# A change to a kernel

A Trainium2 kernel in Tile. Each change is traced through the code before it is run; then its result is given, and at the end why.

## The reference

~~~python
import numpy as np
import jax
import jax.numpy as jnp
def _softmax(x, axis=-1):
    return jax.nn.softmax(x, axis=axis)
def _gelu(x):
    return jax.nn.gelu(x, approximate=True)
def _silu(x):
    return jax.nn.silu(x)
def _sigmoid(x):
    return jax.nn.sigmoid(x)
def _layernorm(x, axis=-1, eps=1e-05):
    m = jnp.mean(x, axis=axis, keepdims=True)
    v = jnp.var(x, axis=axis, keepdims=True)
    return (x - m) / jnp.sqrt(v + eps)
def _scatter_add(tgt, idx, src, axis=0):
    return tgt.at[idx].add(src)
def _segment_sum(src, seg, n):
    return jax.ops.segment_sum(src, seg, n)
kernel_name = 'mk_gnn_ffn_d1_gnn_r8_8e7c6c'
def setup_inputs(seed: int=0):
    np.random.seed(seed)
    _w = jnp.asarray
    def _rec_inputs():
        import jax
        import jax.numpy as jnp
        _gk = jax.random.key(seed)
        x = -0.0002117 + 1 * jax.random.normal(jax.random.fold_in(_gk, 1), (6250, 256), jnp.float32)
        src = jax.random.randint(jax.random.fold_in(_gk, 2), (100000,), 0, 6250, jnp.int32)
        dst = jnp.minimum((6250 * jax.random.uniform(jax.random.fold_in(_gk, 3), (100000,)) ** 2.0).astype(jnp.int32), 49999)
        _o = jnp.argsort(dst, stable=True)
        src = src[_o]
        dst = dst[_o]
        edge_attr_2 = jax.random.uniform(jax.random.fold_in(_gk, 11), (100000, 2), jnp.float32, 0.0, 1)
        return (x, src, dst, edge_attr_2)
    x, src, dst, edge_attr_2 = _rec_inputs()
    def _L0_gnn_setup():
        import jax, jax.numpy as jnp
        import numpy as np
        N_NODES = 12500
        N_EDGES = 200000
        IN_FEATS = 256
        OUT_FEATS = 64
        NUM_HEADS = 4
        key = jax.random.key(seed)
        k_h, k_adj, k_dir, k_wf, k_wr, k_af = jax.random.split(key, 6)
        h = jax.random.normal(k_h, (N_NODES, IN_FEATS), dtype=jnp.float32)
        adj = jax.random.randint(k_adj, (2, N_EDGES), 0, N_NODES, dtype=jnp.int64)
        bit = jax.random.randint(k_dir, (N_EDGES,), 0, 2).astype(jnp.float32)
        direction = jnp.stack([bit, 1.0 - bit], axis=1)
        s_w = float(np.sqrt(6.0 / (IN_FEATS + OUT_FEATS)))
        s_a = float(np.sqrt(6.0 / (NUM_HEADS + OUT_FEATS)))
        W_forward = jax.random.uniform(k_wf, (OUT_FEATS, IN_FEATS), jnp.float32, -s_w, s_w)
        W_reverse = jax.random.uniform(k_wr, (OUT_FEATS, IN_FEATS), jnp.float32, -s_w, s_w)
        attn_forward = jax.random.uniform(k_af, (1, NUM_HEADS, OUT_FEATS), jnp.float32, -s_a, s_a)
        return {'h': h, 'adj': adj, 'direction': direction, 'W_forward': W_forward, 'W_reverse': W_reverse, 'attn_forward': attn_forward}
    _L0_gnn_all = _L0_gnn_setup()
    _L0_gnn_in = {k: v for k, v in _L0_gnn_all.items() if k in ('W_forward', 'W_reverse', 'attn_forward')}
    del _L0_gnn_all
    def _L0_ffn_setup():
        import math
        import jax, jax.numpy as jnp
        import numpy as np
        CAPACITY_FACTOR = 1.25
        key = jax.random.key(seed)
        ks = jax.random.split(key, 5)
        B, L, D, F, E = (8, 1024, 256, 1024, 8)
        h = jax.random.normal(ks[0], (B, L, D), dtype=jnp.float32)
        gate_w = jax.random.normal(ks[1], (D, E), dtype=jnp.float32) * 0.02
        gate_b = jnp.zeros((E,), dtype=jnp.float32)
        w1 = jax.random.normal(ks[2], (E, D, F), dtype=jnp.float32) * (1.0 / math.sqrt(D))
        b1 = jnp.zeros((E, F), dtype=jnp.float32)
        w2 = jax.random.normal(ks[3], (E, F, D), dtype=jnp.float32) * (1.0 / math.sqrt(F))
        b2 = jnp.zeros((E, D), dtype=jnp.float32)
        return {'h': h, 'gate_w': gate_w, 'gate_b': gate_b, 'w1': w1, 'b1': b1, 'w2': w2, 'b2': b2}
    _L0_ffn_all = _L0_ffn_setup()
    _L0_ffn_in = {k: v for k, v in _L0_ffn_all.items() if k in ('gate_w', 'gate_b', 'w1', 'b1', 'w2', 'b2')}
    del _L0_ffn_all
    return {'x': x, 'src': src, 'dst': dst, 'edge_attr_2': edge_attr_2, 'L0_gnn_W_forward': _L0_gnn_in['W_forward'], 'L0_gnn_W_reverse': _L0_gnn_in['W_reverse'], 'L0_gnn_attn_forward': _L0_gnn_in['attn_forward'], 'L0_ffn_gate_w': _L0_ffn_in['gate_w'], 'L0_ffn_gate_b': _L0_ffn_in['gate_b'], 'L0_ffn_w1': _L0_ffn_in['w1'], 'L0_ffn_b1': _L0_ffn_in['b1'], 'L0_ffn_w2': _L0_ffn_in['w2'], 'L0_ffn_b2': _L0_ffn_in['b2']}
def reference(x, src, dst, edge_attr_2, L0_gnn_W_forward, L0_gnn_W_reverse, L0_gnn_attn_forward, L0_ffn_gate_w, L0_ffn_gate_b, L0_ffn_w1, L0_ffn_b1, L0_ffn_w2, L0_ffn_b2):
    import jax
    import jax.numpy as jnp
    def _L0_gnn_ref(h, adj, direction, W_forward, W_reverse, attn_forward):
        import jax, jax.numpy as jnp
        import numpy as np
        N_NODES = 12500
        N_EDGES = 200000
        IN_FEATS = 256
        OUT_FEATS = 64
        NUM_HEADS = 4
        N = h.shape[0]
        H = attn_forward.shape[1]
        h_fwd = h @ W_forward.T
        h_rev = h @ W_reverse.T
        src, dst = (adj[0], adj[1])
        messages = h_fwd[src] * direction[:, 0:1] + h_rev[src] * direction[:, 1:2]
        scores = jnp.einsum('ef,hf->eh', messages, attn_forward[0])
        scores = jax.nn.leaky_relu(scores, negative_slope=0.2)
        exp_scores = jnp.exp(scores - scores.max(axis=0, keepdims=True))
        sum_exp = jax.ops.segment_sum(exp_scores, dst, num_segments=N)
        norm = exp_scores / (sum_exp[dst] + 1e-10)
        outs = [jax.ops.segment_sum(messages * norm[:, hd:hd + 1], dst, num_segments=N) for hd in range(H)]
        out = jnp.stack(outs, axis=1)
        return out.reshape(N, -1)
    def _L0_ffn_ref(h, gate_w, gate_b, w1, b1, w2, b2):
        import math
        import jax, jax.numpy as jnp
        import numpy as np
        CAPACITY_FACTOR = 1.25
        B, L, D = h.shape
        E = gate_w.shape[1]
        T = B * L
        C = max(1, math.ceil(CAPACITY_FACTOR * T / E))
        x = h.reshape(T, D)
        logits = x @ gate_w + gate_b
        probs = jax.nn.softmax(logits, axis=-1)
        idx = jnp.argmax(probs, axis=-1)
        prb = jnp.take_along_axis(probs, idx[:, None], axis=1)[:, 0]
        one_hot = jax.nn.one_hot(idx, E, dtype=jnp.float32)
        pos = (jnp.cumsum(one_hot, axis=0) * one_hot).sum(-1).astype(jnp.int32) - 1
        kept = pos < C
        pos_safe = jnp.where(kept, pos, C)
        buf = jnp.zeros((E, C, D), dtype=h.dtype).at[idx, pos_safe].set(x, mode='drop')
        hmid = jax.nn.relu(jnp.einsum('ecd,edf->ecf', buf, w1) + b1[:, None, :])
        ybuf = jnp.einsum('ecf,efd->ecd', hmid, w2) + b2[:, None, :]
        pos_g = jnp.minimum(pos, C - 1)
        y_tok = ybuf[idx, pos_g] * (prb * kept)[:, None]
        y = y_tok.reshape(B, L, D)
        y = jnp.nan_to_num(y, nan=0.0, posinf=10000.0, neginf=-10000.0)
        return y
    edge_index = jnp.stack([src, dst])
    x = x + _L0_gnn_ref(_layernorm(x, axis=-1), edge_index, edge_attr_2, L0_gnn_W_forward, L0_gnn_W_reverse, L0_gnn_attn_forward)
    x = x + _L0_ffn_ref(_layernorm(x, axis=-1)[None], L0_ffn_gate_w, L0_ffn_gate_b, L0_ffn_w1, L0_ffn_b1, L0_ffn_w2, L0_ffn_b2)[0]
    return x
~~~

## The kernel

This version passes the check below. Parts that the changes do not touch are left out, as marked.

~~~python
from contextlib import ExitStack
import concourse.bass as bass
import concourse.tile as tile
from concourse import mybir
from concourse._compat import with_exitstack
from concourse.masks import make_identity
F32 = mybir.dt.float32
I32 = mybir.dt.int32
AF = mybir.ActivationFunctionType
OP = mybir.AluOpType
AX = mybir.AxisListType
# ... lines 12 to 18 stand in the diff
    src: bass.AP,
    dst: bass.AP,
    edge_attr: bass.AP,
    w_fwd: bass.AP,
    w_rev: bass.AP,
    attn: bass.AP,
    gate_w: bass.AP,
    gate_b: bass.AP,
    w1: bass.AP,
    b1: bass.AP,
    w2: bass.AP,
    b2: bass.AP,
    out: bass.AP,
):
    nc = tc.nc
    N, D = x.shape
    NE = src.shape[0]
    _, H, O = attn.shape
    E, _, FF = w1.shape
    DC, FC = D // P, FF // P
    EPS = 1e-5
    CAP = max(1, -((-5 * N) // (4 * E)))
    CH = 7
    NT = -(-N // P)
    NCK = NT // CH
    assert NT == NCK * CH
    LAST = N - (NT - 1) * P
    EC = -(-NE // P)
    PAD0 = NE - (P - 1) * EC
    G = 8
    groups = [(j, min(j + G, EC)) for j in range(0, EC, G)]
    NG = len(groups)
    KEEP = 34
    MS = O + H
    ROW = 2 * MS
    ACC = H * O + H
    NTAB = 4
    TROWS = -(-(N + P + 1) // P) * P
    TRASH = N
    NSLOT = E * CAP
    const = ctx.enter_context(tc.tile_pool(name="const", bufs=1))
    wpool = ctx.enter_context(tc.tile_pool(name="wexp", bufs=2))
    dram = ctx.enter_context(tc.tile_pool(name="dram", bufs=1, space=bass.MemoryType.DRAM))
    ident = const.tile([P, P], F32, name="ident")
    make_identity(nc, ident)
    before = const.tile([P, P], F32, name="before")
    nc.gpsimd.memset(before, 1.0)
    nc.gpsimd.affine_select(out=before, in_=before, compare_op=OP.is_gt, fill=0.0, base=0,
                            pattern=[[-1, P]], channel_multiplier=1)
    upto = const.tile([P, P], F32, name="upto")
    nc.gpsimd.memset(upto, 1.0)
    nc.gpsimd.affine_select(out=upto, in_=upto, compare_op=OP.is_ge, fill=0.0, base=0,
                            pattern=[[1, P]], channel_multiplier=-1)
    ones = const.tile([P, P], F32, name="ones")
    nc.vector.memset(ones, 1.0)
    eps_t = const.tile([P, 1], F32, name="eps_t")
    nc.vector.memset(eps_t, EPS)
    zeros = const.tile([P, 1024], F32, name="zeros")
# ... lines 77 to 79 left out
    nc.gpsimd.affine_select(out=big, in_=big, compare_op=OP.is_gt, fill=-1e30, base=P - 1,
                            pattern=[[0, 1]], channel_multiplier=-1)
    node_tab = dram.tile([N, ROW], F32, name="node_tab")
    tabs = [dram.tile([TROWS, ACC], F32, name=f"tab{k}") for k in range(NTAB)]
    buf = dram.tile([NSLOT + NT * P, D], F32, name="buf")
    ybuf = dram.tile([NSLOT + 1, D], F32, name="ybuf")
# ... lines 86 to 88 left out
        flat = t[0:rows, :].rearrange("r c -> (r c)").rearrange("(p n) -> p n", p=P)
# ... lines 90 to 92 left out
    def load_nodes(t, c):
        r0 = c * CH * P
        if c < NCK - 1:
            nc.sync.dma_start(t, x[r0:r0 + CH * P, :].rearrange("(n p) d -> p n d", p=P))
            return
        nc.vector.memset(t[96:P, CH - 1, :], 0.0)
        r1 = (NT - 1) * P
        nc.sync.dma_start(t[:, :CH - 1, :], x[r0:r1, :].rearrange("(n p) d -> p n d", p=P))
        nc.sync.dma_start(t[:LAST, CH - 1, :], x[r1:N, :])
    def store_nodes(to, t, c):
        r0 = c * CH * P
        if c < NCK - 1:
            nc.sync.dma_start(to[r0:r0 + CH * P, :].rearrange("(n p) d -> p n d", p=P), t)
            return
        r1 = (NT - 1) * P
        nc.sync.dma_start(to[r0:r1, :].rearrange("(n p) d -> p n d", p=P), t[:, :CH - 1, :])
        nc.sync.dma_start(to[r1:N, :], t[:LAST, CH - 1, :])
    def layernorm(pool, h, t):
        st = pool.tile([P, CH, nc.vector.BN_STATS_DIM], F32, name="ln_st")
        mv = pool.tile([P, CH, nc.vector.BN_AGGR_DIM], F32, name="ln_mv")
        for n in range(CH):
            nc.vector.bn_stats(st[:, n, :], t[:, n, :])
            nc.vector.bn_aggr(mv[:, n, :], st[:, n, :])
        sd = pool.tile([P, CH], F32, name="ln_sd")
        nc.scalar.activation(sd, mv[:, :, 1], AF.Sqrt, bias=eps_t)
        rs = pool.tile([P, CH], F32, name="ln_rs")
        nc.vector.reciprocal(rs, sd)
        for n in range(CH):
            nc.vector.tensor_scalar(h[:, n, :], t[:, n, :], mv[:, n, 0:1], rs[:, n:n + 1],
                                    op0=OP.subtract, op1=OP.mult)
    def transpose_rows(psum, pool, h, n, copy):
        pt = psum.tile([P, DC, P], F32, name="pt")
        for d in range(DC):
            nc.tensor.transpose(pt[:, d, :], h[:, n, d * P:(d + 1) * P], ident)
        ht = pool.tile([P, DC, P], F32, name="ht", bufs=4)
        copy(ht, pt)
        return ht
    with tc.tile_pool(name="p1", bufs=2) as p1, \
            tc.tile_pool(name="ps1", bufs=2, space=bass.MemoryType.PSUM) as ps1:
        wcat = p1.tile([P, DC, ROW], F32, name="wcat", bufs=1)
        an = p1.tile([H, O], F32, name="an", bufs=1)
        nc.sync.dma_start(an, attn[0])
        pa = ps1.tile([O, H], F32, name="pw", bufs=2)
        nc.tensor.transpose(pa, an, ident[:H, :H])
        at = p1.tile([O, H], F32, name="at", bufs=1)
        nc.vector.tensor_copy(at, pa)
        for k, w in enumerate((w_fwd, w_rev)):
            wn = p1.tile([O, D], F32, name="wn")
            nc.sync.dma_start(wn, w)
            for d in range(DC):
                pw = ps1.tile([P, O], F32, name="pw", bufs=2)
                nc.tensor.transpose(pw, wn[:, d * P:(d + 1) * P], ident[:O, :O])
                nc.vector.tensor_copy(wcat[:, d, k * MS:k * MS + O], pw)
                pv = ps1.tile([P, H], F32, name="pw", bufs=2)
# ... lines 147 to 149 left out
            xt = p1.tile([P, CH, D], F32, name="xt", bufs=3)
# ... lines 151 to 153 left out
            nt = p1.tile([P, CH, ROW], F32, name="nt")
            for n in range(CH):
                ht = transpose_rows(ps1, p1, h, n, nc.scalar.copy)
                pn = ps1.tile([P, ROW], F32, name="pn")
# ... lines 158 to 165 left out
    edges = ctx.enter_context(ExitStack())
    ep = edges.enter_context(tc.tile_pool(name="edges", bufs=1))
    srci = ep.tile([P, EC], I32, name="srci")
    dsti = ep.tile([P, EC], I32, name="dsti")
    ea = ep.tile([P, EC, 2], F32, name="ea")
# ... lines 171 to 184 left out
    dstf = ep.tile([P, EC], F32, name="dstf")
    nc.vector.tensor_copy(dstf, dsti)
    tri = ep.tile([P, 1], I32, name="tri")
    nc.gpsimd.iota(tri, pattern=[[0, 1]], base=TRASH, channel_multiplier=1)
# ... lines 189 to 192 left out
    sc = ep.tile([P, EC, H], F32, name="sc")
    gmax = ep.tile([P, NG, H], F32, name="gmax")
    kept_m = [ep.tile([P, G, O], F32, name=f"msg{g}") for g in range(KEEP)]
    far_m = [dram.tile([P, G, O], F32, name=f"far{g}") for g in range(KEEP, NG)]
    with tc.tile_pool(name="p2", bufs=4) as p2:
        for g, (j0, j1) in enumerate(groups):
            n = j1 - j0
            gt = p2.tile([P, G, ROW], F32, name="gt")
# ... lines 201 to 218 left out
    with tc.tile_pool(name="p3", bufs=2) as p3, \
            tc.tile_pool(name="ps3", bufs=2, space=bass.MemoryType.PSUM) as ps3:
        pmax = p3.tile([P, H], F32, name="pmax", bufs=1)
        nc.vector.tensor_reduce(pmax, gmax.rearrange("p g h -> p h g"), AX.X, OP.max)
        pm = ps3.tile([P, H, P], F32, name="pd")
        for hd in range(H):
# ... lines 225 to 265 left out
                pv = ps3.tile([P, ACC], F32, name="pv", bufs=4)
# ... lines 267 to 274 left out
    late = ctx.enter_context(tc.tile_pool(name="late", bufs=1))
    x2 = [late.tile([P, CH, D], F32, name=f"x2_{c}") for c in range(NCK)]
    weight = late.tile([P, NT], F32, name="weight")
    to_get = late.tile([P, NT], I32, name="to_get")
    to_put = late.tile([P, NT], I32, name="to_put")
    carry = late.tile([P, E], F32, name="carry")
    nc.vector.memset(carry, 0.0)
    gw = late.tile([P, DC, E], F32, name="gw")
    nc.sync.dma_start(gw, gate_w.rearrange("(c p) e -> p c e", p=P))
    gb = late.tile([P, E], F32, name="gb")
    nc.sync.dma_start(gb, bass.AP(tensor=gate_b.tensor, offset=gate_b.offset, ap=[[0, P], [1, E]]))
    ii = late.tile([P, NT], I32, name="ii")
    nc.gpsimd.iota(ii[:, :E], pattern=[[-1, E]], base=E, channel_multiplier=0)
    rank = late.tile([P, E], F32, name="rank")
    nc.vector.tensor_copy(rank, ii[:, :E])
    base = late.tile([P, E], F32, name="base")
    nc.vector.tensor_scalar(base, rank, -float(CAP), float(CAP * E), op0=OP.mult, op1=OP.add)
    ij = late.tile([P, NT], I32, name="ij")
    nc.gpsimd.iota(ij, pattern=[[P, NT]], base=NSLOT, channel_multiplier=1)
    own = late.tile([P, NT], F32, name="own")
    nc.vector.tensor_copy(own, ij)
    valid = late.tile([P, NT], F32, name="valid")
    nc.vector.tensor_scalar(valid, own, float(NSLOT + N), None, op0=OP.is_lt)
    puts = []
    with tc.tile_pool(name="p4", bufs=2) as p4, \
            tc.tile_pool(name="ps4", bufs=2, space=bass.MemoryType.PSUM) as ps4:
# ... lines 301 to 312 left out
            den = p4.tile([P, CH, H], F32, name="den")
# ... lines 314 to 318 left out
            h = p4.tile([P, CH, D], F32, name="h2", bufs=3)
            layernorm(p4, h, x2[c])
            lg = p4.tile([P, CH, E], F32, name="lg")
            for n in range(CH):
                ht = transpose_rows(ps4, p4, h, n, nc.scalar.copy)
                pl = ps4.tile([P, E], F32, name="pl")
# ... lines 325 to 327 left out
            def wide(a):
                return a.unsqueeze(2).to_broadcast([P, CH, E])
            def every(a):
                return a.unsqueeze(1).to_broadcast([P, CH, E])
            top = p4.tile([P, CH], F32, name="top")
            nc.vector.tensor_reduce(top, lg, AX.X, OP.max)
            hot = p4.tile([P, CH, E], F32, name="hot")
            nc.vector.tensor_tensor(hot, lg, wide(top), OP.is_equal)
            nc.vector.tensor_mul(hot, hot, every(rank))
            first = p4.tile([P, CH], F32, name="first")
# ... lines 338 to 340 left out
            ex = p4.tile([P, CH, E], F32, name="ex")
            nc.scalar.activation(ex, lg, AF.Exp)
            prob = p4.tile([P, CH], F32, name="prob")
            nc.vector.tensor_reduce(prob, ex, AX.X, OP.add)
            nc.vector.reciprocal(prob, prob)
            pre = ps4.tile([P, 2, CH, E], F32, name="pre")
            nc.tensor.matmul(pre[:, 0], upto, hot, start=True, stop=True)
            nc.tensor.matmul(pre[:, 1], ones, hot, start=True, stop=True)
            cum = p4.tile([P, CH, E], F32, name="cum")
# ... lines 350 to 354 left out
            pos = p4.tile([P, CH], F32, name="pos")
            nc.vector.tensor_reduce(pos, cum, AX.X, OP.add)
            nc.vector.tensor_mul(ex, hot, every(base))
            slot = p4.tile([P, CH], F32, name="slot")
            nc.vector.tensor_reduce(slot, ex, AX.X, OP.add)
            nc.vector.scalar_tensor_tensor(slot, pos, -1.0, slot, op0=OP.add, op1=OP.add)
            has = p4.tile([P, CH], F32, name="has")
# ... lines 362 to 364 left out
            tmp = p4.tile([P, CH], F32, name="tmp")
# ... lines 366 to 378 left out
    with tc.tile_pool(name="p5", bufs=2) as p5, \
            tc.tile_pool(name="ps5", bufs=2, space=bass.MemoryType.PSUM) as ps5:
        b1n = p5.tile([E * FC, P], F32, name="b1n", bufs=1)
        nc.sync.dma_start(b1n, b1.rearrange("e (c p) -> (e c) p", p=P))
        pb = ps5.tile([P, E * FC], F32, name="pt5")
        nc.tensor.transpose(pb, b1n, ident[:E * FC, :E * FC])
        b1t = p5.tile([P, E * FC], F32, name="b1t", bufs=1)
        nc.vector.tensor_copy(b1t, pb)
        b2b = p5.tile([P, E, D], F32, name="b2b", bufs=1)
        nc.sync.dma_start(b2b, bass.AP(tensor=b2.tensor, offset=b2.offset, ap=[[0, P], [D, E], [1, D]]))
        half = -(-CAP // 2)
        spans = [(0, half), (half, CAP)]
        rows = [(r, min(r + P, CAP)) for r in range(0, CAP, P)]
        for e in range(E):
            w1t = wpool.tile([P, DC, FF], F32, name="w1t")
            nc.sync.dma_start(w1t, w1[e].rearrange("(c p) f -> p c f", p=P))
            w2t = wpool.tile([P, FC, D], F32, name="w2t")
            nc.sync.dma_start(w2t, w2[e].rearrange("(c p) d -> p c d", p=P))
            xT = p5.tile([P, DC, CAP], F32, name="xT")
            for q in range(0, len(rows), 2):
                pt = ps5.tile([P, DC, 2 * P], F32, name="pt5")
                for i, (a, b) in enumerate(rows[q:q + 2]):
                    xe = p5.tile([P, D], F32, name="xe", bufs=8)
                    nc.scalar.dma_start(xe[:b - a, :], buf[e * CAP + a:e * CAP + b, :])
                    for d in range(DC):
                        nc.tensor.transpose(pt[:, d, i * P:i * P + b - a],
                                            xe[:b - a, d * P:(d + 1) * P], ident[:b - a, :b - a])
                a0, b0 = rows[q][0], rows[min(q + 1, len(rows) - 1)][1]
                nc.vector.tensor_copy(xT[:, :, a0:b0], pt[:, :, :b0 - a0])
            hid = []
            for f in range(FC):
                hf = p5.tile([P, CAP], F32, name="hf", bufs=12)
                for a, b in spans:
                    ph = ps5.tile([P, half], F32, name="ph", bufs=3)
                    for d in range(DC):
                        nc.tensor.matmul(ph[:, :b - a], w1t[:, d, f * P:(f + 1) * P], xT[:, d, a:b],
                                         start=(d == 0), stop=(d == DC - 1))
                    nc.scalar.activation(hf[:, a:b], ph[:, :b - a], AF.Relu,
                                         bias=b1t[:, e * FC + f:e * FC + f + 1])
                hid.append(hf)
            for a, b in rows:
                k = b - a
                py = ps5.tile([P, D], F32, name="py")
                for f in range(FC):
                    nc.tensor.matmul(py[:k, :], hid[f][:, a:b], w2t[:, f, :],
                                     start=(f == 0), stop=(f == FC - 1))
                y = p5.tile([P, D], F32, name="y", bufs=4)
                nc.vector.tensor_add(y[:k, :], py[:k, :], b2b[:k, e, :])
                up = p5.tile([P, D], F32, name="up")
                nc.vector.tensor_scalar(up[:k, :], y[:k, :], 0.0, None, op0=OP.max)
                nc.vector.scalar_tensor_tensor(y[:k, :], y[:k, :], 0.0, up[:k, :],
                                               op0=OP.min, op1=OP.add)
                nc.sync.dma_start(ybuf[e * CAP + a:e * CAP + b, :], y[:k, :])
    with tc.tile_pool(name="p6", bufs=2) as p6:
        for c in range(NCK):
            t = p6.tile([P, CH, D], F32, name="yt")
            for n in range(CH):
                j = c * CH + n
                yg = p6.tile([P, D], F32, name="yg", bufs=4)
                nc.gpsimd.indirect_dma_start(
                    out=yg, out_offset=None, in_=ybuf,
                    in_offset=bass.IndirectOffsetOnAxis(ap=to_get[:, j:j + 1], axis=0))
                nc.scalar.activation(t[:, n, :], yg, AF.Copy, scale=weight[:, j:j + 1])
            fin = p6.tile([P, CH, D], I32, name="fin")
            nc.vector.tensor_scalar(fin, t, 0.0, 0.0, op0=OP.mult, op1=OP.is_equal)
            o = p6.tile([P, CH, D], F32, name="o")
            nc.vector.tensor_scalar(o, t, 1e4, -1e4, op0=OP.min, op1=OP.max)
# ... lines 446 to 451 stand in the diff
def kernel(**inputs):
    import numpy as _np
    import concourse.bacc as _bacc
    import concourse.tile as _tile
    from concourse import mybir as _mybir
    from concourse.bass_utils import run_bass_kernel_spmd as _run
    nc = _bacc.Bacc("TRN2", target_bir_lowering=False, num_devices=1)
    arrays, args = {}, []
    for name in _INS:
        a = _np.ascontiguousarray(inputs[name])
        arrays[f"in_{name}_dram"] = a
        args.append(nc.dram_tensor(f"in_{name}_dram", a.shape, _mybir.dt.from_np(a.dtype), kind="ExternalInput").ap())
    for i, (shape, dtype) in enumerate(_OUTS):
        dt = _mybir.dt.from_np(_np.dtype(dtype))
        args.append(nc.dram_tensor(f"out_{i}_dram", shape, dt, kind="ExternalOutput").ap())
    with _tile.TileContext(nc) as tc:
        kernel_body(tc, *args)
    r = _run(nc, [arrays], core_ids=[0])
    got = tuple(r.results[0][f"out_{i}_dram"] for i in range(len(_OUTS)))
    return got[0]
~~~

## The check

Each version is built for the chip and then run in the instruction-level simulator with its race detector on. The run must end, and the outputs must be finite and agree with the reference within bounds. A version can fail by a data race, a semaphore race, a deadlock, NaN or inf, wrong values, a read of memory that it has not written, or a refusal by the build. The simulator fills memory that was never written with NaN and refuses most reads of bytes that still belong to an earlier tile. Tile gives a tile its slot at its first write; tiles of one tag take their slots in the order in which the code first writes them, while other ready work may be reordered; a deadlock over slots is found when the kernel is built.

## Change 1, to the kernel above

~~~diff
--- before.py
+++ after.py
@@ -12,7 +12,7 @@
 P = 128
 FLT_MAX = 3.4028234663852886e38
 @with_exitstack
-def kernel_body(
+def general_path(
     ctx: ExitStack,
     tc: tile.TileContext,
     x: bass.AP,
@@ -446,6 +446,499 @@
             nc.vector.copy_predicated(o, fin, t)
             nc.vector.tensor_add(o, o, x2[c])
             store_nodes(out, o, c)
+@with_exitstack
+def kernel_body(
+    ctx: ExitStack,
+    tc: tile.TileContext,
+    x: bass.AP,
+    src: bass.AP,
+    dst: bass.AP,
+    edge_attr: bass.AP,
+    w_fwd: bass.AP,
+    w_rev: bass.AP,
+    attn: bass.AP,
+    gate_w: bass.AP,
+    gate_b: bass.AP,
+    w1: bass.AP,
+    b1: bass.AP,
+    w2: bass.AP,
+    b2: bass.AP,
+    out: bass.AP,
+):
+    nc = tc.nc
+    N, D = x.shape
+    NE = src.shape[0]
+    _, H, O = attn.shape
+    E, _, FF = w1.shape
+    DC, FC = D // P, FF // P
+    EPS = 1e-5
+    CAP = max(1, -((-5 * N) // (4 * E)))
+    CH = 7
+    NT = -(-N // P)
+    NCK = NT // CH
+    assert NT == NCK * CH
+    LAST = N - (NT - 1) * P
+    MS = O + H
+    ROW = 2 * MS
+    ACC = H * O + H
+    ET = -(-NE // P)
+    EFULL = NE // P
+    EREST = NE - EFULL * P
+    GT = 6
+    NG = -(-ET // GT)
+    EB = -(-ET // P)
+    SPREAD = 40.0
+    TROWS = P + NT * P
+    NSLOT = E * CAP
+    flags = ctx.enter_context(tc.tile_pool(name="flags", bufs=1))
+    bad_i = flags.tile([1, 1], I32, name="bad_i")
+    dram = ctx.enter_context(tc.tile_pool(name="dram", bufs=1, space=bass.MemoryType.DRAM))
+    node_tab = dram.tile([N, ROW], F32, name="node_tab")
+    sums = dram.tile([TROWS, ACC], F32, name="sums")
+    buf = dram.tile([NSLOT + NT * P, D], F32, name="buf")
+    ybuf = dram.tile([NSLOT + 1, D], F32, name="ybuf")
+    fast = ctx.enter_context(ExitStack())
+    const = fast.enter_context(tc.tile_pool(name="const", bufs=1))
+    wpool = fast.enter_context(tc.tile_pool(name="wexp", bufs=2))
+    ident = const.tile([P, P], F32, name="ident")
+    make_identity(nc, ident)
+    upto = const.tile([P, P], F32, name="upto")
+    nc.gpsimd.memset(upto, 1.0)
+    nc.gpsimd.affine_select(out=upto, in_=upto, compare_op=OP.is_ge, fill=0.0, base=0,
+                            pattern=[[1, P]], channel_multiplier=-1)
+    first_row = const.tile([P, P], F32, name="first_row")
+    nc.gpsimd.memset(first_row, 1.0)
+    nc.gpsimd.affine_select(out=first_row, in_=first_row, compare_op=OP.is_ge, fill=0.0, base=0,
+                            pattern=[[0, P]], channel_multiplier=-1)
+    ones = const.tile([P, P], F32, name="ones")
+    nc.vector.memset(ones, 1.0)
+    eps_t = const.tile([P, 1], F32, name="eps_t")
+    nc.vector.memset(eps_t, EPS)
+    zeros = const.tile([P, 1024], F32, name="zeros")
+    nc.vector.memset(zeros, 0.0)
+    no_edge = const.tile([P, 1], F32, name="no_edge")
+    nc.gpsimd.memset(no_edge, 0.0)
+    nc.gpsimd.affine_select(out=no_edge, in_=no_edge, compare_op=OP.is_ge, fill=-1e30,
+                            base=EREST - 1, pattern=[[0, 1]], channel_multiplier=-1)
+    iq = const.tile([P, P], I32, name="iq")
+    nc.gpsimd.iota(iq, pattern=[[1, P]], base=0, channel_multiplier=0)
+    lane = const.tile([P, P], F32, name="lane")
+    nc.vector.tensor_copy(lane, iq)
+    ip = const.tile([P, 1], I32, name="ip")
+    nc.gpsimd.iota(ip, pattern=[[0, 1]], base=0, channel_multiplier=1)
+    part_id = const.tile([P, 1], F32, name="part_id")
+    nc.vector.tensor_copy(part_id, ip)
+    def load_nodes(t, c):
+        r0 = c * CH * P
+        if c < NCK - 1:
+            nc.sync.dma_start(t, x[r0:r0 + CH * P, :].rearrange("(n p) d -> p n d", p=P))
+            return
+        nc.vector.memset(t[96:P, CH - 1, :], 0.0)
+        r1 = (NT - 1) * P
+        nc.sync.dma_start(t[:, :CH - 1, :], x[r0:r1, :].rearrange("(n p) d -> p n d", p=P))
+        nc.sync.dma_start(t[:LAST, CH - 1, :], x[r1:N, :])
+    def store_nodes(to, t, c):
+        r0 = c * CH * P
+        if c < NCK - 1:
+            nc.sync.dma_start(to[r0:r0 + CH * P, :].rearrange("(n p) d -> p n d", p=P), t)
+            return
+        r1 = (NT - 1) * P
+        nc.sync.dma_start(to[r0:r1, :].rearrange("(n p) d -> p n d", p=P), t[:, :CH - 1, :])
+        nc.sync.dma_start(to[r1:N, :], t[:LAST, CH - 1, :])
+    def layernorm(pool, h, t):
+        st = pool.tile([P, CH, nc.vector.BN_STATS_DIM], F32, name="ln_st")
+        mv = pool.tile([P, CH, nc.vector.BN_AGGR_DIM], F32, name="ln_mv")
+        for n in range(CH):
+            nc.vector.bn_stats(st[:, n, :], t[:, n, :])
+            nc.vector.bn_aggr(mv[:, n, :], st[:, n, :])
+        sd = pool.tile([P, CH], F32, name="ln_sd")
+        nc.scalar.activation(sd, mv[:, :, 1], AF.Sqrt, bias=eps_t)
+        rs = pool.tile([P, CH], F32, name="ln_rs")
+        nc.vector.reciprocal(rs, sd)
+        for n in range(CH):
+            nc.vector.tensor_scalar(h[:, n, :], t[:, n, :], mv[:, n, 0:1], rs[:, n:n + 1],
+                                    op0=OP.subtract, op1=OP.mult)
+    def transpose_rows(psum, pool, h, n, copy):
+        pt = psum.tile([P, DC, P], F32, name="pt")
+        for d in range(DC):
+            nc.tensor.transpose(pt[:, d, :], h[:, n, d * P:(d + 1) * P], ident)
+        ht = pool.tile([P, DC, P], F32, name="ht", bufs=4)
+        copy(ht, pt)
+        return ht
+    with tc.tile_pool(name="p1", bufs=2) as p1, \
+            tc.tile_pool(name="ps1", bufs=2, space=bass.MemoryType.PSUM) as ps1:
+        wcat = p1.tile([P, DC, ROW], F32, name="wcat", bufs=1)
+        an = p1.tile([H, O], F32, name="an", bufs=1)
+        nc.sync.dma_start(an, attn[0])
+        pa = ps1.tile([O, H], F32, name="pw", bufs=2)
+        nc.tensor.transpose(pa, an, ident[:H, :H])
+        at = p1.tile([O, H], F32, name="at", bufs=1)
+        nc.vector.tensor_copy(at, pa)
+        for k, w in enumerate((w_fwd, w_rev)):
+            wn = p1.tile([O, D], F32, name="wn")
+            nc.sync.dma_start(wn, w)
+            for d in range(DC):
+                pw = ps1.tile([P, O], F32, name="pw", bufs=2)
+                nc.tensor.transpose(pw, wn[:, d * P:(d + 1) * P], ident[:O, :O])
+                nc.vector.tensor_copy(wcat[:, d, k * MS:k * MS + O], pw)
+                pv = ps1.tile([P, H], F32, name="pw", bufs=2)
+                nc.tensor.matmul(pv, wn[:, d * P:(d + 1) * P], at, start=True, stop=True)
+                nc.vector.tensor_copy(wcat[:, d, k * MS + O:(k + 1) * MS], pv)
+        for c in range(NCK):
+            xt = p1.tile([P, CH, D], F32, name="xt", bufs=3)
+            load_nodes(xt, c)
+            h = p1.tile([P, CH, D], F32, name="h")
+            layernorm(p1, h, xt)
+            nt = p1.tile([P, CH, ROW], F32, name="nt")
+            for n in range(CH):
+                ht = transpose_rows(ps1, p1, h, n, nc.scalar.copy)
+                pn = ps1.tile([P, ROW], F32, name="pn")
+                for d in range(DC):
+                    nc.tensor.matmul(pn, ht[:, d, :], wcat[:, d, :], start=(d == 0), stop=(d == DC - 1))
+                nc.vector.tensor_copy(nt[:, n, :], pn)
+            store_nodes(node_tab, nt, c)
+    edges = fast.enter_context(ExitStack())
+    ep = edges.enter_context(tc.tile_pool(name="edges", bufs=1))
+    EW = EB * P
+    srci = ep.tile([P, EW], I32, name="srci")
+    dstf = ep.tile([P, EW], F32, name="dstf")
+    ea = ep.tile([P, 2, EW], F32, name="ea")
+    with tc.tile_pool(name="pi", bufs=1) as pi, \
+            tc.tile_pool(name="psi", bufs=2, space=bass.MemoryType.PSUM) as psi:
+        raw_s = pi.tile([P, EB, P], I32, name="raw_s")
+        raw_d = pi.tile([P, EB, P], I32, name="raw_d")
+        raw_a = pi.tile([P, EB, 2 * P], F32, name="raw_a")
+        BF = EFULL // P
+        RT = EFULL - BF * P
+        nc.vector.memset(raw_s[:, BF, :], 0)
+        nc.vector.memset(raw_d[:, BF, :], N - 1)
+        nc.vector.memset(raw_a[:, BF, :], 0.0)
+        for t, a, w in ((raw_s, src, 1), (raw_d, dst, 1), (raw_a, edge_attr, 2)):
+            flat = a if w == 1 else a.rearrange("e k -> (e k)")
+            w *= P
+            nc.scalar.dma_start(t[:, 0:BF, :], flat[0:BF * P * w].rearrange("(b q e) -> q b e", q=P, e=w))
+            nc.scalar.dma_start(t[0:RT, BF, :],
+                                flat[BF * P * w:EFULL * w].rearrange("(q e) -> q e", e=w))
+            nc.scalar.dma_start(t[RT:RT + 1, BF, 0:EREST * w // P],
+                                flat[EFULL * w:].rearrange("(q e) -> q e", q=1))
+        fs = pi.tile([P, EB, P], F32, name="fs")
+        nc.vector.tensor_copy(fs, raw_s)
+        fd = pi.tile([P, EB, P], F32, name="fd")
+        nc.vector.tensor_copy(fd, raw_d)
+        aa = raw_a.rearrange("p b (e k) -> p b e k", k=2)
+        for b0 in range(0, EB, 4):
+            b1_ = min(b0 + 4, EB)
+            k = b1_ - b0
+            for to, of in ((srci, fs), (dstf, fd), (ea[:, 0], aa[:, :, :, 0]), (ea[:, 1], aa[:, :, :, 1])):
+                pt = psi.tile([P, 4, P], F32, name="pti")
+                for b in range(b0, b1_):
+                    nc.tensor.transpose(pt[:, b - b0, :], of[:, b, :], ident)
+                nc.vector.tensor_copy(to[:, b0 * P:b1_ * P].rearrange("p (b q) -> p b q", b=k), pt[:, :k, :])
+    ends = ep.tile([P, NG + 1], F32, name="ends")
+    nc.vector.memset(ends, float(N - 1))
+    with tc.tile_pool(name="psf", bufs=1, space=bass.MemoryType.PSUM) as psf:
+        pf = psf.tile([P, NG], F32, name="pf")
+        nc.tensor.matmul(pf, first_row, dstf[:, 0:GT * NG:GT], start=True, stop=True)
+        nc.vector.tensor_copy(ends[:, 0:NG], pf)
+    top = ends[:, 1:NG + 1]
+    local = ep.tile([P, ET], F32, name="local")
+    GF = ET // GT
+    nc.vector.tensor_sub(local[:, 0:GF * GT].rearrange("p (g j) -> p g j", j=GT),
+                         dstf[:, 0:GF * GT].rearrange("p (g j) -> p g j", j=GT),
+                         top[:, 0:GF].unsqueeze(2).to_broadcast([P, GF, GT]))
+    nc.vector.tensor_sub(local[:, GF * GT:ET], dstf[:, GF * GT:ET],
+                         top[:, GF:NG].to_broadcast([P, ET - GF * GT]))
+    nc.vector.tensor_scalar(local, local, float(P - 1), None, op0=OP.add)
+    low = ep.tile([P, NG], F32, name="low")
+    nc.vector.tensor_sub(low, ends[:, 0:NG], top)
+    nc.vector.tensor_scalar(low, low, float(P - 1), None, op0=OP.add)
+    carry_from = ep.tile([P, NG], F32, name="carry_from")
+    nc.vector.tensor_scalar(carry_from, low, part_id, None, op0=OP.is_equal)
+    base_f = ep.tile([1, NG], F32, name="base_f")
+    nc.vector.tensor_scalar(base_f, top[0:1, :], 1.0, 1.0, op0=OP.add, op1=OP.max)
+    nc.vector.tensor_scalar(base_f, base_f, float(N), None, op0=OP.min)
+    base_i = ep.tile([1, NG], I32, name="base_i")
+    nc.vector.tensor_copy(base_i, base_f)
+    wrong = ep.tile([P, 4], F32, name="wrong")
+    t0 = ep.tile([P, ET], F32, name="t0")
+    nc.vector.tensor_sub(t0[:, 0:GF * GT].rearrange("p (g j) -> p g j", j=GT),
+                         local[:, 0:GF * GT].rearrange("p (g j) -> p g j", j=GT),
+                         low[:, 0:GF].unsqueeze(2).to_broadcast([P, GF, GT]))
+    nc.vector.tensor_sub(t0[:, GF * GT:ET], local[:, GF * GT:ET],
+                         low[:, GF:NG].to_broadcast([P, ET - GF * GT]))
+    nc.vector.tensor_reduce(wrong[:, 0:1], local, AX.X, OP.max)
+    nc.vector.tensor_scalar(wrong[:, 0:1], wrong[:, 0:1], float(P - 1), None, op0=OP.is_gt)
+    nc.vector.tensor_reduce(wrong[:, 1:2], t0, AX.X, OP.min)
+    nc.vector.tensor_scalar(wrong[:, 1:2], wrong[:, 1:2], 0.0, None, op0=OP.is_lt)
+    nc.vector.tensor_reduce(wrong[:, 2:3], low, AX.X, OP.min)
+    nc.vector.tensor_scalar(wrong[:, 2:3], wrong[:, 2:3], 0.0, None, op0=OP.is_lt)
+    nc.vector.tensor_scalar(wrong[:, 3:4], top[:, 0:1], float(P - 1), None, op0=OP.is_gt)
+    nc.sync.dma_start(sums[P + N:TROWS, :], zeros[0:TROWS - P - N, 0:ACC])
+    batches = [[NG - 1]] + [[g, g - 1] for g in range(NG - 2, -1, -2)]
+    assert batches[-1][-1] == 0
+    GB = 2 * GT
+    gmax = ep.tile([P, len(batches), H], F32, name="gmax")
+    shift = ep.tile([P, H], F32, name="shift")
+    ZN = 8
+    zt = [ep.tile([P, ZN, P], F32, name=f"zt{k}") for k in range(2)]
+    for z in zt:
+        nc.vector.memset(z, 0.0)
+    with tc.tile_pool(name="p2", bufs=3) as p2, \
+            tc.tile_pool(name="ps2", bufs=2, space=bass.MemoryType.PSUM) as ps2:
+        def over_partitions(to, t):
+            pm = ps2.tile([P, H, P], F32, name="pm", bufs=1)
+            for hd in range(H):
+                nc.tensor.transpose(pm[:, hd, :], t[:, hd:hd + 1].to_broadcast([P, P]), ident)
+            nc.vector.tensor_reduce(to, pm, AX.X, OP.max)
+        before = None
+        n_done = 0
+        for b, gs in enumerate(batches):
+            i0, i1 = gs[-1] * GT, min((gs[0] + 1) * GT, ET)
+            n = i1 - i0
+            gt = p2.tile([P, GB, ROW], F32, name="gt", bufs=4)
+            for i in range(i1 - 1, i0 - 1, -1):
+                nc.gpsimd.indirect_dma_start(
+                    out=gt[:, i - i0, :], out_offset=None, in_=node_tab,
+                    in_offset=bass.IndirectOffsetOnAxis(ap=srci[:, i:i + 1], axis=0))
+            fw, rv = gt[:, :n, 0:MS], gt[:, :n, MS:ROW]
+            nc.vector.tensor_mul(fw, fw, ea[:, 0, i0:i1].unsqueeze(2).to_broadcast([P, n, MS]))
+            nc.vector.tensor_mul(rv, rv, ea[:, 1, i0:i1].unsqueeze(2).to_broadcast([P, n, MS]))
+            m = p2.tile([P, GB, MS], F32, name="m")
+            nc.vector.tensor_add(m[:, :n, :], fw, rv)
+            sc = p2.tile([P, GB, H], F32, name="sc")
+            s = sc[:, :n, :]
+            nc.vector.scalar_tensor_tensor(s, m[:, :n, O:MS], 0.2, m[:, :n, O:MS],
+                                           op0=OP.mult, op1=OP.max)
+            if i1 == ET:
+                nc.vector.tensor_scalar(sc[:, n - 1, :], sc[:, n - 1, :], no_edge, None, op0=OP.add)
+            nc.vector.tensor_reduce(gmax[:, b, :], s.rearrange("p j h -> p h j"), AX.X, OP.max)
+            if b == 0:
+                over_partitions(shift, gmax[:, 0, :])
+            nc.vector.tensor_sub(s, s, shift.unsqueeze(1).to_broadcast([P, n, H]))
+            v = p2.tile([P, GB, ACC], F32, name="v")
+            w = v[:, :n, H * O:ACC]
+            nc.scalar.activation(w, s, AF.Exp)
+            nc.vector.tensor_mul(
+                v[:, :n, 0:H * O].rearrange("p n (h o) -> p n h o", h=H),
+                m[:, :n, 0:O].unsqueeze(2).to_broadcast([P, n, H, O]),
+                w.unsqueeze(3).to_broadcast([P, n, H, O]))
+            hot = p2.tile([P, GB, P], F32, name="hot")
+            nc.vector.tensor_tensor(hot[:, :n, :], lane.unsqueeze(1).to_broadcast([P, n, P]),
+                                    local[:, i0:i1].unsqueeze(2).to_broadcast([P, n, P]), OP.is_equal)
+            for g in gs:
+                tiles = list(range(min((g + 1) * GT, ET) - 1, g * GT - 1, -1))
+                pv = ps2.tile([P, ACC], F32, name="pv", bufs=3)
+                for i in tiles:
+                    nc.tensor.matmul(pv, hot[:, i - i0, :], v[:, i - i0, :], start=(i == tiles[0]),
+                                     stop=(i == tiles[-1] and before is None))
+                if before is not None:
+                    k = n_done % ZN
+                    z = zt[n_done // ZN % 2]
+                    if k == 0:
+                        g0 = max(g + 1 - ZN + 1, 0)
+                        nz = g + 1 - g0 + 1
+                        nc.vector.tensor_copy(z[:, 0:nz, P - 1], carry_from[:, g0:g + 2])
+                        z_at = g0
+                    nc.tensor.matmul(pv, z[:, g + 1 - z_at, :], before, start=False, stop=True)
+                    n_done += 1
+                r = p2.tile([P, ACC], F32, name="r", bufs=4)
+                nc.scalar.copy(r, pv)
+                row = nc.values_load(base_i[0:1, g:g + 1], engines=(mybir.EngineType.SP,), min_val=1,
+                                     max_val=N, skip_runtime_bounds_check_because="clamped to 1..N")
+                nc.sync.dma_start(sums[bass.ds(row, P), :], r)
+                before = r
+        pmax = ep.tile([P, H], F32, name="pmax")
+        nc.vector.tensor_reduce(pmax, gmax.rearrange("p b h -> p h b"), AX.X, OP.max)
+        over = ep.tile([P, H], F32, name="over")
+        over_partitions(over, pmax)
+        nc.vector.tensor_sub(over, over, shift)
+        tiny = const.tile([P, H], F32, name="tiny")
+        nc.vector.tensor_scalar(tiny, over, SPREAD, None, op0=OP.min)
+        nc.scalar.activation(tiny, tiny, AF.Exp)
+        nc.vector.tensor_scalar(tiny, tiny, 1e-10, None, op0=OP.mult)
+        bad = ep.tile([P, 2], F32, name="bad")
+        nc.vector.tensor_reduce(bad[:, 0:1], over, AX.X, OP.max)
+        nc.vector.tensor_scalar(bad[:, 0:1], bad[:, 0:1], SPREAD, 0.0, op0=OP.is_le, op1=OP.is_equal)
+        nc.vector.tensor_reduce(bad[:, 1:2], wrong, AX.X, OP.max)
+        nc.vector.tensor_reduce(bad[:, 0:1], bad, AX.X, OP.max)
+        pb_ = ps2.tile([P, 1], F32, name="pm", bufs=1)
+        nc.tensor.matmul(pb_, ones, bad[:, 0:1], start=True, stop=True)
+        nc.vector.tensor_copy(bad_i, pb_[0:1, :])
+    edges.close()
+    late = fast.enter_context(tc.tile_pool(name="late", bufs=1))
+    x2 = [late.tile([P, CH, D], F32, name=f"x2_{c}") for c in range(NCK)]
+    weight = late.tile([P, NT], F32, name="weight")
+    to_get = late.tile([P, NT], I32, name="to_get")
+    to_put = late.tile([P, NT], I32, name="to_put")
+    carry = late.tile([P, E], F32, name="carry")
+    nc.vector.memset(carry, 0.0)
+    gw = late.tile([P, DC, E], F32, name="gw")
+    nc.sync.dma_start(gw, gate_w.rearrange("(c p) e -> p c e", p=P))
+    gb = late.tile([P, E], F32, name="gb")
+    nc.sync.dma_start(gb, bass.AP(tensor=gate_b.tensor, offset=gate_b.offset, ap=[[0, P], [1, E]]))
+    nc.sync.dma_start(ybuf[NSLOT:NSLOT + 1, :], zeros[0:1, :D])
+    ii = late.tile([P, NT], I32, name="ii")
+    nc.gpsimd.iota(ii[:, :E], pattern=[[-1, E]], base=E, channel_multiplier=0)
+    rank = late.tile([P, E], F32, name="rank")
+    nc.vector.tensor_copy(rank, ii[:, :E])
+    base = late.tile([P, E], F32, name="base")
+    nc.vector.tensor_scalar(base, rank, -float(CAP), float(CAP * E), op0=OP.mult, op1=OP.add)
+    ij = late.tile([P, NT], I32, name="ij")
+    nc.gpsimd.iota(ij, pattern=[[P, NT]], base=NSLOT, channel_multiplier=1)
+    own = late.tile([P, NT], F32, name="own")
+    nc.vector.tensor_copy(own, ij)
+    valid = late.tile([P, NT], F32, name="valid")
+    nc.vector.tensor_scalar(valid, own, float(NSLOT + N), None, op0=OP.is_lt)
+    puts = []
+    with tc.tile_pool(name="p4", bufs=2) as p4, \
+            tc.tile_pool(name="ps4", bufs=2, space=bass.MemoryType.PSUM) as ps4:
+        for c in range(NCK):
+            n0, n1 = c * CH, (c + 1) * CH
+            r0 = n0 * P
+            load_nodes(x2[c], c)
+            part = [p4.tile([P, CH, ACC], F32, name="part")]
+            nc.scalar.dma_start(part[0], sums[P + r0:P + r0 + CH * P, :].rearrange("(n p) a -> p n a", p=P))
+            den = p4.tile([P, CH, H], F32, name="den")
+            nc.vector.tensor_add(den, part[0][:, :, H * O:ACC], tiny.unsqueeze(1).to_broadcast([P, CH, H]))
+            nc.vector.reciprocal(den, den)
+            attn_out = part[0][:, :, 0:H * O].rearrange("p n (h o) -> p n h o", h=H)
+            nc.vector.tensor_mul(attn_out, attn_out, den.unsqueeze(3).to_broadcast([P, CH, H, O]))
+            nc.vector.tensor_add(x2[c], x2[c], part[0][:, :, 0:H * O])
+            h = p4.tile([P, CH, D], F32, name="h2", bufs=3)
+            layernorm(p4, h, x2[c])
+            lg = p4.tile([P, CH, E], F32, name="lg")
+            for n in range(CH):
+                ht = transpose_rows(ps4, p4, h, n, nc.scalar.copy)
+                pl = ps4.tile([P, E], F32, name="pl")
+                for d in range(DC):
+                    nc.tensor.matmul(pl, ht[:, d, :], gw[:, d, :], start=(d == 0), stop=(d == DC - 1))
+                nc.vector.tensor_add(lg[:, n, :], pl, gb)
+            def wide(a):
+                return a.unsqueeze(2).to_broadcast([P, CH, E])
+            def every(a):
+                return a.unsqueeze(1).to_broadcast([P, CH, E])
+            top = p4.tile([P, CH], F32, name="top")
+            nc.vector.tensor_reduce(top, lg, AX.X, OP.max)
+            hot = p4.tile([P, CH, E], F32, name="hot")
+            nc.vector.tensor_tensor(hot, lg, wide(top), OP.is_equal)
+            nc.vector.tensor_mul(hot, hot, every(rank))
+            first = p4.tile([P, CH], F32, name="first")
+            nc.vector.tensor_reduce(first, hot, AX.X, OP.max)
+            nc.vector.tensor_tensor(hot, hot, wide(first), OP.is_equal)
+            nc.vector.tensor_sub(lg, lg, wide(top))
+            ex = p4.tile([P, CH, E], F32, name="ex")
+            nc.scalar.activation(ex, lg, AF.Exp)
+            prob = p4.tile([P, CH], F32, name="prob")
+            nc.vector.tensor_reduce(prob, ex, AX.X, OP.add)
+            nc.vector.reciprocal(prob, prob)
+            pre = ps4.tile([P, 2, CH, E], F32, name="pre")
+            nc.tensor.matmul(pre[:, 0], upto, hot, start=True, stop=True)
+            nc.tensor.matmul(pre[:, 1], ones, hot, start=True, stop=True)
+            cum = p4.tile([P, CH, E], F32, name="cum")
+            for n in range(CH):
+                nc.vector.tensor_copy(cum[:, n, :], carry)
+                nc.vector.tensor_add(carry, carry, pre[:, 1, n, :])
+            nc.vector.tensor_add(cum, cum, pre[:, 0])
+            nc.vector.tensor_mul(cum, cum, hot)
+            pos = p4.tile([P, CH], F32, name="pos")
+            nc.vector.tensor_reduce(pos, cum, AX.X, OP.add)
+            nc.vector.tensor_mul(ex, hot, every(base))
+            slot = p4.tile([P, CH], F32, name="slot")
+            nc.vector.tensor_reduce(slot, ex, AX.X, OP.add)
+            nc.vector.scalar_tensor_tensor(slot, pos, -1.0, slot, op0=OP.add, op1=OP.add)
+            has = p4.tile([P, CH], F32, name="has")
+            nc.vector.scalar_tensor_tensor(has, pos, float(CAP), valid[:, n0:n1],
+                                           op0=OP.is_le, op1=OP.mult)
+            nc.vector.tensor_mul(weight[:, n0:n1], prob, has)
+            tmp = p4.tile([P, CH], F32, name="tmp")
+            nc.vector.tensor_sub(tmp, slot, own[:, n0:n1])
+            nc.vector.tensor_mul(tmp, tmp, has)
+            nc.vector.tensor_add(to_put[:, n0:n1], tmp, own[:, n0:n1])
+            nc.vector.scalar_tensor_tensor(tmp, slot, -float(NSLOT), has, op0=OP.add, op1=OP.mult)
+            nc.vector.tensor_scalar(to_get[:, n0:n1], tmp, float(NSLOT), None, op0=OP.add)
+            for n in range(CH):
+                put = nc.gpsimd.indirect_dma_start(
+                    out=buf,
+                    out_offset=bass.IndirectOffsetOnAxis(ap=to_put[:, n0 + n:n0 + n + 1], axis=0),
+                    in_=h[:, n, :], in_offset=None)
+                for other in puts:
+                    tc.declare_no_dep(put.ins, other.ins, reason="each token has a row of its own")
+                puts.append(put)
+    with tc.tile_pool(name="p5", bufs=2) as p5, \
+            tc.tile_pool(name="ps5", bufs=2, space=bass.MemoryType.PSUM) as ps5:
+        b1n = p5.tile([E * FC, P], F32, name="b1n", bufs=1)
+        nc.sync.dma_start(b1n, b1.rearrange("e (c p) -> (e c) p", p=P))
+        pb = ps5.tile([P, E * FC], F32, name="pt5")
+        nc.tensor.transpose(pb, b1n, ident[:E * FC, :E * FC])
+        b1t = p5.tile([P, E * FC], F32, name="b1t", bufs=1)
+        nc.vector.tensor_copy(b1t, pb)
+        b2b = p5.tile([P, E, D], F32, name="b2b", bufs=1)
+        nc.sync.dma_start(b2b, bass.AP(tensor=b2.tensor, offset=b2.offset, ap=[[0, P], [D, E], [1, D]]))
+        half = -(-CAP // 2)
+        spans = [(0, half), (half, CAP)]
+        rows = [(r, min(r + P, CAP)) for r in range(0, CAP, P)]
+        for e in range(E):
+            w1t = wpool.tile([P, DC, FF], F32, name="w1t")
+            nc.sync.dma_start(w1t, w1[e].rearrange("(c p) f -> p c f", p=P))
+            w2t = wpool.tile([P, FC, D], F32, name="w2t")
+            nc.sync.dma_start(w2t, w2[e].rearrange("(c p) d -> p c d", p=P))
+            xT = p5.tile([P, DC, CAP], F32, name="xT")
+            for q in range(0, len(rows), 2):
+                pt = ps5.tile([P, DC, 2 * P], F32, name="pt5")
+                for i, (a, b) in enumerate(rows[q:q + 2]):
+                    xe = p5.tile([P, D], F32, name="xe", bufs=8)
+                    nc.scalar.dma_start(xe[:b - a, :], buf[e * CAP + a:e * CAP + b, :])
+                    for d in range(DC):
+                        nc.tensor.transpose(pt[:, d, i * P:i * P + b - a],
+                                            xe[:b - a, d * P:(d + 1) * P], ident[:b - a, :b - a])
+                a0, b0 = rows[q][0], rows[min(q + 1, len(rows) - 1)][1]
+                nc.vector.tensor_copy(xT[:, :, a0:b0], pt[:, :, :b0 - a0])
+            hid = []
+            for f in range(FC):
+                hf = p5.tile([P, CAP], F32, name="hf", bufs=12)
+                for a, b in spans:
+                    ph = ps5.tile([P, half], F32, name="ph", bufs=3)
+                    for d in range(DC):
+                        nc.tensor.matmul(ph[:, :b - a], w1t[:, d, f * P:(f + 1) * P], xT[:, d, a:b],
+                                         start=(d == 0), stop=(d == DC - 1))
+                    nc.scalar.activation(hf[:, a:b], ph[:, :b - a], AF.Relu,
+                                         bias=b1t[:, e * FC + f:e * FC + f + 1])
+                hid.append(hf)
+            for a, b in rows:
+                k = b - a
+                py = ps5.tile([P, D], F32, name="py")
+                for f in range(FC):
+                    nc.tensor.matmul(py[:k, :], hid[f][:, a:b], w2t[:, f, :],
+                                     start=(f == 0), stop=(f == FC - 1))
+                y = p5.tile([P, D], F32, name="y", bufs=4)
+                nc.vector.tensor_add(y[:k, :], py[:k, :], b2b[:k, e, :])
+                up = p5.tile([P, D], F32, name="up")
+                nc.vector.tensor_scalar(up[:k, :], y[:k, :], 0.0, None, op0=OP.max)
+                nc.vector.scalar_tensor_tensor(y[:k, :], y[:k, :], 0.0, up[:k, :],
+                                               op0=OP.min, op1=OP.add)
+                nc.sync.dma_start(ybuf[e * CAP + a:e * CAP + b, :], y[:k, :])
+    with tc.tile_pool(name="p6", bufs=2) as p6:
+        for c in range(NCK):
+            t = p6.tile([P, CH, D], F32, name="yt")
+            for n in range(CH):
+                j = c * CH + n
+                yg = p6.tile([P, D], F32, name="yg", bufs=4)
+                nc.gpsimd.indirect_dma_start(
+                    out=yg, out_offset=None, in_=ybuf,
+                    in_offset=bass.IndirectOffsetOnAxis(ap=to_get[:, j:j + 1], axis=0))
+                nc.scalar.activation(t[:, n, :], yg, AF.Copy, scale=weight[:, j:j + 1])
+            fin = p6.tile([P, CH, D], I32, name="fin")
+            nc.vector.tensor_scalar(fin, t, 0.0, 0.0, op0=OP.mult, op1=OP.is_equal)
+            o = p6.tile([P, CH, D], F32, name="o")
+            nc.vector.tensor_scalar(o, t, 1e4, -1e4, op0=OP.min, op1=OP.max)
+            nc.vector.copy_predicated(o, fin, t)
+            nc.vector.tensor_add(o, o, x2[c])
+            store_nodes(out, o, c)
+    fast.close()
+    bad_v = nc.values_load(bad_i[0:1, 0:1], min_val=0, max_val=P,
+                           skip_runtime_bounds_check_because="a count over 128 partitions")
+    with tc.If(bad_v > 0):
+        general_path(tc, x, src, dst, edge_attr, w_fwd, w_rev, attn, gate_w, gate_b, w1, b1, w2, b2, out)
 _INS = ['x', 'src', 'dst', 'edge_attr_2', 'L0_gnn_W_forward', 'L0_gnn_W_reverse', 'L0_gnn_attn_forward',
         'L0_ffn_gate_w', 'L0_ffn_gate_b', 'L0_ffn_w1', 'L0_ffn_b1', 'L0_ffn_w2', 'L0_ffn_b2']
 _OUTS = [((6250, 256), 'float32')]
~~~

### Trace

1. Hunks.
- Hunk 1 renames the old body `general_path`.
- Hunk 2 adds a new `kernel_body`: DRAM tiles `node_tab`, `sums`, `buf`, `ybuf`; phase p1; edge loading and transposes (`pi`, `psi`); window indices (`ends`, `top`, `local`, `low`, `carry_from`, `base_i`, `wrong`); a batch loop (`p2`, `ps2`: `pm`, `pv`) that writes `sums` at register rows; p4 to p6; and `tc.If(bad_v > 0)` around `general_path`.

2. Constants. N=6250, NT=49, NCK=7, LAST=106, CAP=977, NSLOT=7816, MS=68, ROW=136, ACC=260. ET=782, EFULL=781, EREST=32, NG=131, EB=7, EW=896, GF=130, TROWS=6400, BF=6, RT=13.

3. Edge loading. The memsets fill block 6 of `raw_s`, `raw_d` (value 6249) and `raw_a`. DMAs then write blocks 0..5, rows 0..12 of block 6, and 32 (or 64) elements of row 13, which is tile 781. All bytes that `fs` and `fd` read are written. After the transpose, `srci[p, i]` is edge 128i+p. `pti` is 4×128×4 = 2048 bytes, one bank. Indices below 6250 are exact in fp32. VectorE does the PSUM reads, which is legal.

4. Windows. `dstf[:, 0:786:6]` gives 131 columns inside 896, and `pf` is 524 bytes. `first_row` keeps partition 0 only, so `ends[:, g]` is the first dst of group g, and `top[g] = ends[g+1]`, with 6249 last. Can `wrong` fire? dst = 6250·u², so the sparsest density is 8 edges per node near the top. A group of 768 edges spans about 96 nodes, with a deviation of about 4, under 127. `low` and `t0` stay non-negative because dst is sorted. `top[:, 0]` is near 6250·(0.00768)² = 0.37, so 0. `over` is a difference of score maxima, a few units against `SPREAD` 40. `bad_i` should be 0, so `general_path` is built but not run.

5. Batches. `range(129, -1, -2)` ends at 1, so the last batch is [1, 0] and the assert holds. Batch 0 has i0=780, i1=782, n=2. `no_edge` is -1e30 on partitions 32 and up, so the Exp gives 0 for padding. A middle batch [65, 64] has i0=384, i1=396, n=12=GB. `ps2` holds `pm` (1 bank) and `pv` (1040 bytes, 3 banks): 4 of 8.

6. Carry. Trip g=129: n_done=0, k=0, g0=123, nz=8. `z[:, j, 127] = carry_from[:, 123+j]`, and `z[:, 130-123]` is j=7, the group above. By g=122, n_done=7 and the index is 0. At g=121 the other `zt` is refilled. Last refill: n_done=128, g=1, g0=0, nz=3; index 2, then index 1 for g=0. The matmul adds row `low[g+1]` of `before` to row 127, and both name node `top[g]`. `before` is the previous `r`, and its slot is still live.

7. Rows of `sums`. Window row q is node top−127+q, written to row top+1+q = 128+node, matching the read `sums[P + r0:...]`. Group 130 writes rows 6250..6377. The `zeros` DMA writes 6378..6399. Successive windows overlap because spans are under 128, and group 0 reaches row 1. Rows 128..6399 are all written. Windows overlap in address and the lower group must land last. All are writes to the one tile `sums`, and no `declare_no_dep` is placed on them, so the dependency tracking sees write after write. How the builder bounds `bass.ds(row, P)` is not printed, and nothing is concluded from it.

8. p4. `tiny` is written in `const`, still open until `fast.close()`. The denominator is sum + 1e-10·exp(over), which equals the reference after rescaling by exp(over). Padded rows 6250..6271 read zeros from `sums`, give `den` = 1/tiny (finite), and `x2` is zero there through `memset(t[96:P, CH - 1, :])`. Their layernorm is 0 with eps. `ybuf[NSLOT]` is written from `zeros` before p6.

9. Who writes the new `buf` before p5 reads it? It is a fresh `dram.tile` in the new body. The only write is the scatter `out=buf, out_offset=...to_put`. `to_put` is `slot` for a kept token and `own` (7816 and up) otherwise. So rows below 7816 are written only for kept tokens, at most 6250 of them. p5 reads `buf[e * CAP + a:e * CAP + b, :]` for all 8 experts and all 977 rows: 7816 rows. At least 7816 − 6250 = 1566 of these are never written, whatever the routing and schedule. In the new body `zeros` has two uses, `sums[P + N:TROWS]` and `ybuf[NSLOT]`; the whole body is printed and no fill of `buf` occurs. The old body has a `flat = t[0:rows, :]...` helper whose callers are left out, and it acts on the other body's tiles in any case.

10. Following those bytes. Expert counts average 781, so some expert has fewer than 977 tokens. For such an expert the DMA into `xe` copies unwritten DRAM rows, which the simulator holds as NaN. The transposes put NaN into `pt`; a transpose is a matmul with the identity, as the Trainium skill's page "TensorE: Matmul & The Clock Gate" states, so the NaN reaches the columns of those slots. `xT`, `ph` and `py` carry it along the slot's own column and row. A token column is independent in `ph`, and a token row is independent in `py`, so kept slots stay clean unless the transpose is evaluated as a true product.

11. That last case tested. With `xe` as one operand and contraction over its partitions (slots), NaN×0 from an empty slot would spoil every slot of that 128-row block, kept ones included. The Trainium skill does not say how the simulator evaluates it. If it does spread, `y` passes max(y,0)+min(y,0), and p6 has `copy_predicated` after a clamp; a cleaned value would still be wrong. If it does not spread, p6 gathers only kept slots and row 7816, and the output would be right, but the unwritten read and the NaN on the way have both already happened.

12. Remaining. `ps5` holds `pt5` 2 banks, `ph` (489×4 = 1956 bytes) 3, `py` 2: 7 of 8. `ps4` holds three tags of 2 banks: 6. `p2` takes about 26+10+37+18+4 KiB beside roughly 30 KiB of `edges` and 32 KiB of `wexp`, well inside 208. The end of the `p2` block, `edges.close()` and `fast.close()` free these before `general_path`. Inputs of the two-source VectorE ops start at partition 0.

13. Weighing. Certain on every schedule: p5 reads at least 1566 rows of `buf` that nothing wrote. It shows as an unwritten read at the `xe` DMA or as NaN entering the transposes and matmuls. Possible and earlier: a build refusal or race report around `values_load`, the register-addressed writes to `sums`, or `tc.If`; no printed line establishes one. Since unwritten DRAM is filled with NaN rather than held by an earlier tile, the DMA should go through and the first engine instruction on `xe` should meet NaN. The forecast is failure by NaN, with an unwritten-read report next most likely.

Verdict before the run: it produces NaN or inf (chance of passing: 20 in 100).

### Result

The version produced NaN or inf.

~~~text
NonfiniteError: buf_63 has 25600 nan elements, 78.125%
~~~

## Trying a fix

Steps 9 and 10 found it. The message's total is 25600/0.78125 = 32768 = 128×256, the size of an `xe` tile, so NaN fills 100 rows of 256, which fits empty slots of one expert. The repair must write `buf` rows below `NSLOT` before the scatters.

~~~diff
--- before.py
+++ after.py
@@ -517,4 +517,8 @@
     zeros = const.tile([P, 1024], F32, name="zeros")
     nc.vector.memset(zeros, 0.0)
+    slots = buf[0:NSLOT, :].rearrange("r c -> (r c)").rearrange("(p n) -> p n", p=P)
+    for z0 in range(0, NSLOT * D // P, 1024):
+        z1 = min(z0 + 1024, NSLOT * D // P)
+        nc.sync.dma_start(slots[:, z0:z1], zeros[:, :z1 - z0])
     no_edge = const.tile([P, 1], F32, name="no_edge")
     nc.gpsimd.memset(no_edge, 0.0)
~~~

The 7816×256 elements make 15632 per partition, which fifteen pieces of 1024 and one of 272 cover exactly. Every row that `xe` loads is then zero or a token. The fill precedes the scatters in program order, and `declare_no_dep` names only other scatters, so their order after it should hold. No SBUF or PSUM is added. The risk left is a fault in p5, p6 or the `tc.If` tail that the NaN hid; a pass is likely. Chance of passing: 84 in 100.

The patched version passed the check.

The run confirms that filling `buf` rows 0 to 7815 ends the NaN and that no second fault showed in the simulator; the patched version was not run on a chip. The patch cures the fault and keeps the whole change. It gives up nothing of it beyond sixteen more DMAs on the sync queue ahead of the node loads. The run does not show which expert's block stopped the failing version.

## Why change 1 failed

The rule comes from the check: unwritten memory holds NaN, and NaN that is read on the way can fail the run, as it did here. A scatter covers only the rows that its indices name, so a dense read after it needs a fill of the rest. The same read stands in the passing kernel. Its protection is likely a fill through the `flat = t[0:rows, :]` helper, whose callers are left out.

On a chip (not run), p6 gathers only kept slots and row 7816; whether stale non-finite bytes spread through the transpose is not settled by the printed code.

The trace in hindsight. Step 9 decided it, and its count holds.

Step 13 misplaced the stop: "the DMA should go through and the first engine instruction on `xe` should meet NaN". The message names `buf_63`, so the check likely fired on the DMA's source. That placement was a guess about the simulator.

Step 4 gave a wrong reason for `low`: "non-negative because dst is sorted". Sorting bounds `low` above by 127; a span of at most 127 keeps it non-negative.

The build accepted `values_load`, `bass.ds(row, P)` and `tc.If`, and the patched version keeps them and passes, so no second fault showed there. Step 11's transpose question stays open.

To carry over. When a rewrite allocates a fresh DRAM tile that a scatter fills and a later phase reads densely, count the rows read against the most rows the scatter can write, and find the fill that covers the rest in the new body.
